# Transformer layer: windowed rotary cross-attention, layer norms and quantised feed-forward

A Trainium2 kernel in raw Bass, and a series of changes to it. Each change is traced through the code, then its result is given.

The kernel walks 16 blocks of 256 tokens through layer norm, projection, rotary embedding, windowed attention, output projection and residual, and then runs a quantised feed-forward part over 512-token tiles. Each fp32 operand of the projections is split into a leading part written by the Scalar engine and a remainder written by Vector or Pool, and the Tensor engine multiplies the parts. Every engine has its own instruction stream: a prologue for block 0, then one `step` per block that overlaps the projections of block b + 1 and the output work of block b - 1 with the attention of block b. SBUF buffers and the eight PSUM banks are shared by hand, so counted semaphores such as `w_hi_done`, `w_lo_done`, `rope_step`, `exp_done` and `onorm` are all that orders one engine against another.

## The inputs

The reference program's inputs, by name, type and shape:

~~~text
x: float32 [16, 256, 512]
ctx_1024: float32 [16, 256, 512]
L0_xattn_wq: float32 [512, 512]
L0_xattn_wk: float32 [512, 512]
L0_xattn_wv: float32 [512, 512]
L0_xattn_wo_w: float32 [512, 512]
L0_xattn_wo_b: float32 [512]
L0_ffn_W_in: float32 [512, 2048]
L0_ffn_b_in: float32 [2048]
L0_ffn_W_out: float32 [2048, 512]
L0_ffn_b_out: float32 [512]
~~~

## The kernel

This version passes the check below. Parts that the changes do not touch are left out, as marked.

~~~python
from contextlib import ExitStack
import numpy as np
import concourse.bass as bass
from concourse import mybir
ACT = mybir.ActivationFunctionType
ALU = mybir.AluOpType
AX_X = mybir.AxisListType.X
F32 = mybir.dt.float32
F32R = mybir.dt.float32r
BF16 = mybir.dt.bfloat16
F16 = mybir.dt.float16
I32 = mybir.dt.int32
ABSMAX = bass.bass_isa.ReduceOp.absmax
P = 128
NB, S, D = 16, 256, 512
H, DK = 16, 32
FF = 2048
TOK = NB * S
KC = D // P
NC4 = H // KC
WINDOW = 128
STACK = P // DK
MROW = 3 * DK
SLOTS = 8
HOT = DK + NC4 - 1
FC = FF // P
TT = 512
NT = TOK // TT
SUB = TT // P
KEPT = 2
SPILT = NT - KEPT
EPS = 1e-5
SCORE_SCALE = float(np.sqrt(DK))
CONSTS = 3
TABLES = 5
QMIN = 1e-8
MAGIC = 1.5 * 2.0 ** 23
NEG = float(np.finfo(np.float32).min)
LOADS = 8
RSQRT_SEED = float(0x5F3759DF)
LN_ST = 7
LN_SC = 14
def folded(a, axis):
    return np.concatenate(np.split(a, 2, axis)[:1] + [np.flip(np.split(a, 2, axis)[1], axis)], axis)
def constants():
# ... lines 46 to 55 left out
    hot = np.tile((np.arange(HOT) % NC4 == NC4 - 1).astype(np.float32), (P, 1))
# ... lines 57 to 62 left out
def build(nc, t):
# ... lines 64 to 66 left out
    x1_d = nc.dram_tensor("x1_scratch", [TOK, D], F32, kind="Internal").ap()
# ... lines 68 to 70 left out
    hid_d = nc.dram_tensor("hidden_scratch", [SPILT * FC, P, TT], F32, kind="Internal").ap()
    win_rows = t["winT"].rearrange("(j p) d -> j p d", p=P)
    wout_rows = t["wout"].rearrange("(j p) d -> j p d", p=P)
    with ExitStack() as ctx:
        def sem(name):
            return ctx.enter_context(nc.semaphore(name))
        def sb(name, shape, dt=F32, where=ctx):
            return where.enter_context(nc.sbuf_tensor(name, shape, dt))
# ... lines 79 to 153 left out
        pb.close()
        bank = [ctx.enter_context(nc.psum_tensor(f"bank{i}", [P, 512], F32)) for i in range(8)]
        ring = bank[0:2]
        third = [bank[i] for i in (0, 1, 6, 0, 1, 6, 0, 1, 0, 1, 2, 0, 1, 2, 0, 1)]
        before = [max([m for m in range(n) if third[m] is third[n]], default=None) for n in range(H)]
        kv_bank = bank[2:4]
        q_bank = bank[4:6]
        pv_bank = bank[6:8]
        den_bank = q_bank[1]
        c_in, rope_in, ident_in, b_out_in = sem("c_in"), sem("rope_in"), sem("ident_in"), sem("b_out_in")
        w_in = {n: sem("in_" + n) for n in ("wk", "wq", "wv", "wo")}
        wk_in = [w_in["wk"], sem("in_wk_second")]
        w_hi_done, w_lo_done, const_done, sel_done = sem("w_hi_done"), sem("w_lo_done"), sem("const_done"), sem("sel_done")
        ctx_in, xln_in, xres_in, win_in, x1_out = (sem(n) for n in ("ctx_in", "xln_in", "xres_in", "win_in", "x1_out"))
        ln1_moment, ln1_chain, ln1_norm = sem("ln1_moment"), sem("ln1_chain"), sem("ln1_norm")
        ln2_chain, y2_done, dmax_done, ln2_end = sem("ln2_chain"), sem("y2_done"), sem("dmax_done"), sem("ln2_end")
        xt_mm, xt_hi, xt_lo = sem("xt_mm"), sem("xt_hi"), sem("xt_lo")
        ot_hi, ot_lo = sem("ot_hi"), sem("ot_lo")
        c_hi, c_lo = sem("c_hi"), sem("c_lo")
        v_mm, o_mm, v_done = sem("v_mm"), sem("o_mm"), sem("v_done")
        qk_mm = {n: sem(n + "_mm") for n in ("q", "k")}
# ... lines 175 to 200 left out
        ROPE_OPS = 6
        WQ_OPS = 7
        WO_OPS = 8
        AHEAD = 2
        LN2_OPS = 6
        MAX_COPIES = 2
        STAGED = 16 * (STACK - 1)
        STACKS = {"k": k_st, "q": q_st}
        def steps(e, step):
            step(0, 0, False, False, True, True)
            step(1, 1, False, True, True, True)
            for b in range(2, NB - 2):
                step(b, b % 2, True, True, True, True)
            step(NB - 2, 0, True, True, True, False)
            step(NB - 1, 1, True, True, False, False)
        def wait(e, s, value):
            if isinstance(value, int) and value <= 0:
                return
            e.wait_ge(s, value)
        def chain(e, s, base, separate=False):
            n = [0]
            def link(ins):
                n[0] += 1
                ins.then_inc(s, 1)
                e.wait_ge(s, base + n[0])
                if separate:
                    apart(e)
            link.count = n
            return link
        def rsqrt_seed(dve, link, v, r):
            link(dve.tensor_scalar(r.bitcast(I32), v.bitcast(I32), 1, None, ALU.logical_shift_right))
            link(dve.tensor_scalar(r.bitcast(I32), r.bitcast(I32), -1.0, RSQRT_SEED, ALU.mult, ALU.add))
        def rsqrt(e, link, v, r, tmp):
            for _ in range(3):
                link(e.tensor_tensor(tmp, r, r, ALU.mult))
                yield
                link(e.tensor_tensor(tmp, tmp, v, ALU.mult))
                yield
                link(e.tensor_scalar(tmp, tmp, -0.5, 1.5, ALU.mult, ALU.add))
                yield
                link(e.tensor_tensor(r, r, tmp, ALU.mult))
                yield
        def apart(e):
            e.sem_inc(passed, 1)
# ... lines 245 to 251 left out
        def _(sp):
            def load_ctx(j):
                wait(sp, c_lo, KC * j)
                sp.dma_start(ctx_raw[:], ctx_cols[:, :, bass.ds(j * S, S)]).then_inc(ctx_in, 16)
            def load_xln(j):
                wait(sp, xt_mm, 2 * j)
                sp.dma_start(x_ln[:], x_rows[bass.ds(j, 1)].rearrange("o p s d -> p (o s) d")).then_inc(xln_in, 16)
# ... lines 259 to 263 left out
            def store_x1(j):
                sp.wait_ge(res_done, 2 * j + 2)
                sp.dma_start(x1_rows[bass.ds(j, 1)].rearrange("o p s d -> p (o s) d"), x_res[:]).then_inc(x1_out, 16)
            def load_win(j):
                wait(sp, wq_chain, WQ_OPS * j)
                sp.dma_start(w_raw[:], win_rows[bass.ds(j, 1)].rearrange("o p d -> p (o d)")).then_inc(win_in, 16)
            def stack_group(n, j, i):
                rows = slice(DK * i, DK * (i + 1))
                if i == 0:
                    sp.wait_ge(lo_done[n], KC * (j + 1))
                    apart(sp)
                wait(sp, st_mm, H * (j - 1) + KC * (i + 1))
                for r, part in enumerate({"k": (part_hi, part_lo, part_hi), "q": (part_hi, part_hi, part_lo)}[n]):
                    sp.dma_start(STACKS[n][DK * r:DK * (r + 1), KC * i:KC * (i + 1)].bitcast(F32),
                                 part[n][rows].bitcast(F32)).then_inc(stacked[n][i], 16)
            def stack_max(b):
                sp.wait_ge(mT_done, MAX_COPIES * (b + 1))
                for i in range(1, NC4):
                    sp.dma_start(q_st[MROW:P, KC * i:KC * (i + 1)].bitcast(F32),
                                 q_st[MROW:P, 0:KC].bitcast(F32)).then_inc(max_stacked[i - 1], 16)
            def load_xq(n, par):
                wait(sp, qt_mm, n - 1)
                sp.dma_start(xq[:, par], x1_tiles[bass.ds(n, 1)].rearrange("o p u d -> p (o u) d")).then_inc(b_in_sem[par], 16)
            wsrc = {n: t[n].rearrange("(c p) e -> p c e", p=P) for n in ("wk", "wq", "wv", "wo")}
            load_xln(0)
            sp.dma_start(ident[:], t["c_ident"]).then_inc(ident_in, 16)
            sp.dma_start(sel[:], t["c_sel"]).then_inc(ident_in, 16)
            sp.dma_start(weight_stage["wk"][:, :, 0:S], wsrc["wk"][:, :, 0:S]).then_inc(wk_in[0], 16)
            load_ctx(0)
            sp.dma_start(weight_stage["wk"][:, :, S:D], wsrc["wk"][:, :, S:D]).then_inc(wk_in[1], 16)
            sp.dma_start(weight_stage["wq"], wsrc["wq"]).then_inc(w_in["wq"], 16)
            sp.dma_start(rope[:].rearrange("p a b s -> p a (b s)"), t["c_rope"]).then_inc(rope_in, 16)
            sp.dma_start(weight_stage["wv"], wsrc["wv"]).then_inc(w_in["wv"], 16)
            sp.dma_start(mask[:], t["c_mask"]).then_inc(c_in, 16)
            sp.dma_start(hot[:], t["c_hot"]).then_inc(c_in, 16)
            sp.dma_start(pick[:], t["c_pick"]).then_inc(c_in, 16)
            sp.dma_start(wo_b[:], t["wo_b"]).then_inc(c_in, 16)
            sp.dma_start(b_in[:], t["b_in"]).then_inc(c_in, 16)
            load_xln(1)
            load_ctx(1)
            load_win(0)
            sp.wait_ge(w_lo_done, 3)
            sp.dma_start(weight_stage["wo"], wsrc["wo"]).then_inc(w_in["wo"], 16)
            def stack_part(n, i, r, part):
                sp.dma_start(STACKS[n][DK * r:DK * (r + 1), KC * i:KC * (i + 1)].bitcast(F32),
                             part[n][DK * i:DK * (i + 1)].bitcast(F32)).then_inc(stacked[n][i], 16)
            sp.wait_ge(hi_done["k"], 1)
            for i in range(NC4):
                stack_part("k", i, 0, part_hi)
                stack_part("k", i, 2, part_hi)
            sp.wait_ge(lo_done["k"], KC)
            for i in range(NC4):
                stack_part("k", i, 1, part_lo)
            sp.wait_ge(hi_done["q"], 1)
            for i in range(2):
                stack_part("q", i, 0, part_hi)
                stack_part("q", i, 1, part_hi)
            sp.wait_ge(lo_done["q"], KC)
            for i in range(2):
                stack_part("q", i, 2, part_lo)
            for i in range(2, NC4):
                stack_part("q", i, 0, part_hi)
                stack_part("q", i, 1, part_hi)
                stack_part("q", i, 2, part_lo)
            load_ctx(2)
            def step(b, has_o, has_proj, has_xt, has_next):
                if has_o:
                    load_xres(b - 1)
                if has_xt:
                    load_xln(b + 2)
                stack_max(b)
                if has_proj:
                    stack_group("k", b + 1, 0)
                    stack_group("k", b + 1, 1)
                    stack_group("q", b + 1, 0)
                    stack_group("q", b + 1, 1)
                    load_win(b + 1)
                if has_next:
                    load_ctx(b + 3)
                if has_proj:
                    stack_group("k", b + 1, 2)
                    stack_group("q", b + 1, 2)
                    stack_group("k", b + 1, 3)
                    stack_group("q", b + 1, 3)
                if has_o:
                    store_x1(b - 1)
            step(0, False, True, True, True)
            step(1, True, True, True, True)
            for b in range(2, NB - 4):
                step(b, True, True, True, True)
            for b in range(NB - 4, NB):
                if b == NB - 1:
                    sp.wait_ge(qk_mm["k"], 2 * NB)
                    load_xq(0, 0)
                    load_xq(1, 1)
                step(b, True, b + 1 < NB, b + 2 < NB, b + 3 < NB)
            load_xres(NB - 1)
            store_x1(NB - 1)
            sp.wait_ge(x1_out, 16 * NB)
            sp.wait_ge(a_done, 4)
            sp.dma_start(b_out[:], t["b_out"]).then_inc(b_out_in, 16)
            def load_wout(j, par):
                wait(sp, wo_chain, WO_OPS * (j - 1))
                sp.dma_start(wo_raw[:, par], wout_rows[bass.ds(j, 1)].rearrange("o p d -> p (o d)")).then_inc(wo_raw_in[par], 16)
            def store_hidden(n):
                for f in range(FC):
                    sp.wait_ge(gelu_done, FC * n + f + 1)
                    sp.dma_start(hid_d[bass.ds(FC * n + f, 1)].rearrange("o p t -> p (o t)"), h_ring[:, f % 4]).then_inc(h_out[f % 4], 16)
# ... lines 372 to 385 left out
            def load_xc(i, par, tile):
                wait(sp, qt_mm, NT)
                wait(sp, y_done, SUB * (i - 1))
                sp.dma_start(xq[:, par], x1_tiles[bass.ds(tile, 1)].rearrange("o p u d -> p (o u) d")).then_inc(xc_in[par], 16)
            def store_y(i, u, tile):
                sp.wait_ge(y_done, SUB * i + u + 1)
                sp.dma_start(out_tiles[tile, :, u], o_out[:, u % 2]).then_inc(y_out[u % 2], 16)
            def load_hidden(n, f):
                sp.dma_start(h_ring[:, f % LOADS], hid_d[FC * n + f]).then_inc(h_in[f % LOADS], 16)
            def tile_of(i):
                return SPILT + i if i < KEPT else i - KEPT
# ... lines 397 to 418 left out
        def _(pe):
# ... lines 420 to 424 left out
            def x_transposes(j, s):
                if s == 0:
                    pe.wait_ge(ln1_norm, 2 * j + 2)
                    wait(pe, wt_done, j - 1)
                    wait(pe, den_done, j - 1)
                    wait(pe, rope_step["q"], ROPE_OPS * j)
                for c in range(KC):
                    mm = pe.transpose(q_bank[s][:, c * P:(c + 1) * P], x_ln[:, s, c * P:(c + 1) * P], ident[:])
                mm.then_inc(xt_mm, 1)
# ... lines 434 to 441 left out
            def v_tile(j, s, chunks=range(KC)):
                if chunks[0] == 0:
                    pe.wait_ge(rope_step["k"], ROPE_OPS * (j + 1))
                for c in chunks:
                    tok = slice(s * P, (s + 1) * P)
                    mm = split3(kv_bank[s][:], (cT_hi[:, c, tok], cT_lo[:, c, tok]),
                                (w_hi["wv"][:, c], w_lo["wv"][:, c]), c == 0, c == KC - 1)
                if chunks[-1] == KC - 1:
                    mm.then_inc(v_mm, 1)
            def qk_tile(j, which, half):
                src = (t_hi, t_lo) if which == "q" else (cT_hi, cT_lo)
                if which == "k":
                    if half == 0:
                        pe.wait_ge(c_hi, j + 1)
                        pe.wait_ge(c_lo, KC * (j + 1))
                    wait(pe, res_done, 2 * (j - 2) + half - 1)
                    if half == 0:
                        wait(pe, exp_done, H * (j - 1) - 2)
                elif half == 0:
                    pe.wait_ge(xt_hi, 2 * j + 2)
                    pe.wait_ge(xt_lo, 2 * j + 2)
                dst = (kv_bank if which == "k" else q_bank)[half]
                w = "w" + which
                for a in range(2):
                    e = slice((2 * half + a) * P, (2 * half + a + 1) * P)
                    for c in range(KC):
                        mm = split3(dst[:, a * S:(a + 1) * S], (w_hi[w][:, c, e], w_lo[w][:, c, e]),
                                    (src[0][:, c], src[1][:, c]), c == 0, c == KC - 1)
                mm.then_inc(qk_mm[which], 1)
            def o_products(j, has_proj):
                for s in range(2):
                    tok = slice(s * P, (s + 1) * P)
                    pe.wait_ge(ot_hi, 2 * j + s + 1)
                    pe.wait_ge(ot_lo, 2 * j + s + 1)
                    if s == 0:
                        pe.wait_ge(w_lo_done, 5)
                    if has_proj:
                        pe.wait_ge(v_done, 2 * (j + 2) + s + 1)
                    else:
                        pe.wait_ge(res_done, 2 * j)
                    for c in range(KC):
                        parts = ((t_hi, "hi"), (t_hi, "lo"), (t_lo, "hi"))
                        for m, (part, w) in enumerate(parts):
                            mm = pe.matmul(kv_bank[s][:], part[:, c, tok], (w_hi if w == "hi" else w_lo)["wo"][:, c],
                                           start=c == 0 and m == 0, stop=c == KC - 1 and m == 2)
# ... lines 487 to 489 left out
            def scores(b, n):
                if n % KC == 0:
                    for name in ("k", "q"):
                        pe.wait_ge(stacked[name][n // KC], STAGED * (b + 1))
                if n < 2:
                    wait(pe, exp_done, H * b)
                else:
                    pe.wait_ge(max_done, 2 * (H * b + n - 1))
# ... lines 498 to 507 left out
            def scores_t(b, n, has_o):
# ... lines 509 to 518 left out
                if before[n] is not None:
                    pe.wait_ge(exp_done, H * b + before[n] + 1)
                for kb in range(2):
                    mm = pe.matmul(third[n][:, kb * S:(kb + 1) * S], k_st[:, n, kb * P:(kb + 1) * P],
                                   q_st[:, n], start=True, stop=True)
                mm.then_inc(st_mm, 1)
            def weighted(b, par, i, kb):
                if kb == 0:
                    pe.wait_ge(p_ready, H * b + KC * (i + 1))
                    if i == 0:
                        pe.wait_ge(v_done, 2 * (b + 1))
                        wait(pe, onorm, 2 * b)
                        pe.wait_ge(exp_done, H * b + 6)
                    elif i == 2:
                        pe.wait_ge(mT_done, MAX_COPIES * (b + 1))
                for c in range(KC):
                    n = KC * i + c
                    mm = pe.matmul(pv_bank[i // 2][DK * c:DK * (c + 1), (i % 2) * S:(i % 2 + 1) * S],
                                   v_sb[:, par, kb, n], probs[:, n % SLOTS, kb], start=kb == 0, stop=kb == 1)
                if kb == 1:
                    mm.then_inc(pv_mm, 1)
            def denominators(b, i, kb, has_proj):
# ... lines 541 to 556 left out
            def w_transposes(b, has_proj):
# ... lines 558 to 563 left out
                for c in range(KC):
                    mm = pe.transpose(dst[:, c * P:(c + 1) * P], w_q[:, c * P:(c + 1) * P], ident_b[:])
                mm.then_inc(wt_mm, 1)
            pe.wait_ge(ident_in, 32)
            pe.wait_ge(const_done, CONSTS)
            pe.wait_ge(w_lo_done, 1)
            qk_tile(0, "k", 0)
            x_transposes(0, 0)
            x_transposes(0, 1)
            pe.wait_ge(w_lo_done, 2)
            qk_tile(0, "k", 1)
            pe.wait_ge(w_lo_done, 3)
            qk_tile(0, "q", 0)
            qk_tile(0, "q", 1)
            pe.wait_ge(w_lo_done, 4)
            v_tile(0, 0)
            v_tile(0, 1)
            pe.wait_ge(sel_done, 1)
            LAG = 2 * KC - 1
            def step(b, par, has_c, has_o, has_proj, has_xt):
                tiles = [[] for _ in range(H // 2)]
                if has_proj:
                    tiles[0] += [lambda: qk_tile(b + 1, "k", 0)]
                    tiles[1] += [lambda: qk_tile(b + 1, "k", 1), lambda: x_transposes(b + 1, 0), lambda: x_transposes(b + 1, 1)]
                if has_o:
                    tiles[2] += [lambda: shares(b - 1)]
                if has_proj:
                    tiles[3] += [lambda: qk_tile(b + 1, "q", 0)]
                    tiles[4] += [lambda: qk_tile(b + 1, "q", 1)]
                    tiles[5] += [lambda: v_tile(b + 1, 0)]
                    tiles[6] += [lambda: v_tile(b + 1, 1, range(2))]
                    tiles[7] += [lambda: v_tile(b + 1, 1, range(2, KC))]
                for n in range(H):
                    scores(b, n)
                    if n % 2:
                        for tile in tiles[n // 2]:
                            tile()
                heavy = o_products(b - 1, has_proj) if has_o else iter(())
                def some(count):
                    for _ in range(count):
                        next(heavy, None)
                some(4)
                max_transposes(b)
                some(4)
                for n, count in enumerate((1, 2, 2, 3, 1, 1, 1, 0, 1, 1, 1, 0, 1, 1, 0, 0)):
                    scores_t(b, n, has_o)
                    some(count)
                    if n in (7, 11, 15):
                        clump(b, par, n // KC - 1, has_proj)
                assert next(heavy, "none") == "none"
                w_transposes(b, has_proj)
                clump(b, par, NC4 - 1, has_proj)
# ... lines 616 to 671 left out
        def _(act):
            def split_hi(which, j, src=roped):
                act.wait_ge(rope_step[which], ROPE_OPS * (j + 1))
                for i in range(NC4):
                    wait(act, stacked[which][i], STAGED * j)
                act.copy(part_hi[which][:], src[:]).then_inc(hi_done[which], 1)
            def ctx_hi(j):
                act.wait_ge(ctx_in, 16 * (j + 1))
                wait(act, v_mm, 2 * j)
                act.copy(cT_hi[:], ctx_raw[:]).then_inc(c_hi, 1)
            def norm1(j):
                act.wait_ge(ln1_chain, LN_SC * (j + 1))
                for s in range(2):
                    act.activation(x_ln[:, s], x_ln[:, s], ACT.Identity, bias=nmr[:, s:s + 1],
                                   scale=rstd[:, s:s + 1]).then_inc(ln1_norm, 1)
            def lead(src, s, done):
                act.copy(t_hi[:, :, s * P:(s + 1) * P], src[s][:].rearrange("p (c t) -> p c t", c=KC)).then_inc(done, 1)
            def xt_lead(j, s):
                act.wait_ge(xt_mm, 2 * j + s + 1)
                lead(q_bank, s, xt_hi)
            def oT_copy(j, half):
                act.wait_ge(pv_mm, NC4 * j + 2 * (half + 1))
                if half == 0:
                    wait(act, ot_lo, 2 * j)
                act.copy(oT[:, 2 * half:2 * half + 2].rearrange("p i t -> p (i t)"), pv_bank[half][:]).then_inc(oT_out, 1)
            def ot_lead(j, s, has_q):
                act.wait_ge(onorm, 2 * (j + 1))
                if s == 0 and has_q:
                    act.wait_ge(qk_mm["q"], 2 * (j + 3))
                tok = slice(s * P, (s + 1) * P)
                act.copy(t_hi[:, :, tok], oT[:, :, tok]).then_inc(ot_hi, 1)
            def v_copy(j, par, s):
                act.wait_ge(v_mm, 2 * j + s + 1)
                act.copy(v_sb[:, par, s], kv_bank[s][:].rearrange("p (h d) -> p h d", h=H)).then_inc(v_done, 1)
            def centre(j, s):
                act.wait_ge(ln2_chain, LN2_OPS * j + 3 * s + 2)
                if s == 0:
                    wait(act, dmax_done, 2 * j - 1)
                act.activation(rt[:, s].rearrange("p c t -> p (c t)"), x_res[:, s], ACT.Identity, bias=mv[:, 1, s, 0:1], scale=-1.0).then_inc(y2_done, 1)
            def max_copy(b, i, c=slice(0, KC)):
                act.wait_ge(mT_mm, b + 1)
                act.copy(q_st[MROW:P, KC * i + c.start:KC * i + c.stop, :],
                         pv_bank[1][MROW:P, 0:S].rearrange("p (o t) -> p o t", o=1).to_broadcast([P - MROW, c.stop - c.start, S])).then_inc(mT_done, 1)
            def softmax_exp(b, n):
                act.wait_ge(st_mm, H * b + n + 1)
                if n % KC == 0:
                    wait(act, den_mm, NC4 * b + n // KC - 1)
                act.activation(probs[:, n % SLOTS].rearrange("p k q -> p (k q)"), third[n][:], ACT.Exp,
                               scale=SCORE_SCALE).then_inc(exp_done, 1)
            def weight_hi(n):
                act.wait_ge(w_in[n], 16)
                act.copy(w_hi[n][:], weight_stage[n]).then_inc(w_hi_done, 1)
            def wk_hi(half):
                act.wait_ge(wk_in[half], 16)
                e = slice(half * S, (half + 1) * S)
                act.copy(w_hi["wk"][:, :, e], weight_stage["wk"][:, :, e]).then_inc(w_hi_done, 1)
            wk_hi(0)
            ctx_hi(0)
            norm1(0)
            wk_hi(1)
            weight_hi("wq")
            xt_lead(0, 0)
            xt_lead(0, 1)
            weight_hi("wv")
            act.wait_ge(ident_in, 32)
            act.copy(k_st[MROW:P], sel[MROW:P].rearrange("p (h o) -> p h o", o=1).to_broadcast([P - MROW, H, S])).then_inc(sel_done, 1)
            split_hi("k", 0, oT)
            weight_hi("wo")
            split_hi("q", 0)
            v_copy(0, 0, 0)
            v_copy(0, 0, 1)
            ctx_hi(1)
            def step(b, par, has_c, has_o, has_proj, has_xt):
                if has_proj:
                    norm1(b + 1)
                if has_proj:
                    xt_lead(b + 1, 0)
                    xt_lead(b + 1, 1)
                if has_proj:
                    split_hi("k", b + 1)
                if has_o:
                    ot_lead(b - 1, 0, has_proj)
                    ot_lead(b - 1, 1, has_proj)
                if has_proj:
                    v_copy(b + 1, 1 - par, 0)
                    v_copy(b + 1, 1 - par, 1)
                max_copy(b, 0, slice(0, 2))
                max_copy(b, 0, slice(2, KC))
                for n in range(H):
                    softmax_exp(b, n)
                    if n == 4 and has_proj:
                        split_hi("q", b + 1)
                    if n == 8 and has_xt:
                        ctx_hi(b + 2)
                    if n == 12:
                        oT_copy(b, 0)
                    if n == 13 and has_o:
                        centre(b - 1, 0)
                if has_o:
                    centre(b - 1, 1)
                oT_copy(b, 1)
                act.wait_ge(wt_mm, b + 1)
                act.copy(win_int[:, :, bass.ds(b * P, P)],
                         q_bank[0][:].bitcast(BF16)[:, 0:D].rearrange("p (c f) -> p c f", c=KC)).then_inc(wt_done, 1)
# ... lines 776 to 790 left out
            def lead(n, par):
                act.wait_ge(qt_mm, n + 1)
                for c in range(KC):
                    act.copy(qT_hi[:, par, c], bank[4 + c][:]).then_inc(qt_hi, 1)
            def tile_b(n, par, spilt, more):
                for f in range(FC):
# ... lines 797 to 852 left out
        def _(dve):
            def moments(link, src, which, s):
                link(dve.bn_stats(bn[:, which, s], src[:, s]))
                apart(dve)
                link(dve.bn_aggr(mv[:, which, s], bn[:, which, s]))
            def ln1_moments(j):
                dve.wait_ge(xln_in, 16 * (j + 1))
                wait(dve, ln1_chain, LN_SC * j)
                link = chain(dve, ln1_moment, LN_ST * j)
                moments(link, x_ln, 0, 0)
                moments(link, x_ln, 0, 1)
                wait(dve, ln1_norm, 2 * j)
                apart(dve)
                link(dve.tensor_scalar(veps[:], mv[:, 0, :, 1], EPS, None, ALU.add))
                rsqrt_seed(dve, link, veps[:], rstd[:])
                assert link.count[0] == LN_ST
# ... lines 869 to 873 left out
            def largest(j, s):
                dve.wait_ge(y2_done, 2 * j + s + 1)
                dve.tensor_reduce(dmax[:, bass.ds(2 * j + s, 1)], rt[:, s].rearrange("p c t -> p (c t)"), AX_X, ALU.max,
                                  apply_absolute_value=True).then_inc(dmax_done, 1)
# ... lines 878 to 889 left out
            def split_max(b):
                dve.wait_ge(max_done, 2 * H * (b + 1))
                dve.tensor_scalar(neg_max[:, :, MROW:MROW + H].bitcast(F32R), row_max[:], -1.0, None, ALU.mult).then_inc(msplit, 1)
                dve.wait_ge(msplit, 2 * b + 1)
                dve.scalar_tensor_tensor(out=neg_max[:, :, MROW + H:P].bitcast(F32R), in0=row_max[:], scalar=-1.0,
                                         in1=neg_max[:, :, MROW:MROW + H], op0=ALU.mult, op1=ALU.subtract).then_inc(msplit, 1)
            def rotate(j, which, half, dst=roped, first=False):
                base = ROPE_OPS * j + 3 * half
                a, b = (z[:].rearrange("p (c s) -> p c s", c=2) for z in (q_bank if which == "q" else kv_bank))
                cos, sin = rope[:, 0], rope[:, 1]
                s = rope_step[which]
                if half == 0:
                    dve.wait_ge(qk_mm[which], 2 * (j + 1))
                    if which == "k":
                        wait(dve, lo_done["q"], KC * j)
                        wait(dve, dmax_done, 2 * (j - 2))
                    elif not first:
                        dve.wait_ge(lo_done["k"], KC * (j + 1))
                dve.tensor_tensor(rt[:, 0], a, (cos, sin)[half], ALU.mult).then_inc(s, 1)
                dve.tensor_tensor(rt[:, 1], b, (sin, cos)[half], ALU.mult).then_inc(s, 1)
                dve.wait_ge(s, base + 2)
                dve.tensor_tensor(dst[:, 2 * half:2 * half + 2], rt[:, 0], rt[:, 1],
                                  (ALU.subtract, ALU.add)[half]).then_inc(s, 1)
                dve.wait_ge(s, base + 3)
            def rest(src, s, lead, count, done):
                dve.wait_ge(lead, count)
                tok = slice(s * P, (s + 1) * P)
                dve.tensor_tensor(t_lo[:, :, tok], src[s][:].rearrange("p (c t) -> p c t", c=KC),
                                  t_hi[:, :, tok].bitcast(F32), ALU.subtract).then_inc(done, 1)
            def xt_rest(j, s):
                rest(q_bank, s, xt_hi, 2 * j + s + 1, xt_lo)
            def invert(b):
                dve.wait_ge(den_mm, NC4 * (b + 1))
                wait(dve, share_mm, 2 * b)
                dve.reciprocal(den_r, den_bank[:, 0:S]).then_inc(den_done, 1)
            def normalise(b, half):
                dve.wait_ge(share_mm, 2 * b + half + 1)
                part = oT[:, 2 * half:2 * half + 2].rearrange("p i t -> p (i t)")
                dve.tensor_tensor(part, part, pv_bank[half][:], ALU.mult).then_inc(onorm, 1)
            def quantise_win(b):
                dve.wait_ge(win_in, 16 * (b + 1))
                link = chain(dve, wq_chain, WQ_OPS * b)
                link(dve.tensor_reduce(w_s[:, 0:1], w_raw[:], AX_X, ALU.max, apply_absolute_value=True))
                link(dve.tensor_scalar(w_s[:, 1:2], w_s[:, 0:1], QMIN, None, ALU.max))
                link(dve.reciprocal(w_s[:, 2:3], w_s[:, 1:2]))
                link(dve.tensor_scalar(w_s[:, 3:4], w_s[:, 2:3], 127.0, None, ALU.mult))
                link(dve.tensor_scalar(w_raw[:], w_raw[:], w_s[:, 3:4], MAGIC, ALU.mult, ALU.add))
                wait(dve, wt_mm, b)
                link(dve.tensor_scalar(w_q[:], w_raw[:], MAGIC, None, ALU.subtract))
                link(dve.tensor_copy(win_amax[:, bass.ds(b, 1)], w_s[:, 1:2]))
                assert link.count[0] == WQ_OPS
            ln1_moments(0)
            link = chain(dve, ln1_chain, 0)
            for _ in rsqrt(dve, link, veps[:], rstd[:], nt_t[:]):
                pass
            link(dve.tensor_tensor(nmr[:], mv[:, 0, :, 0], rstd[:], ALU.mult))
            link(dve.tensor_scalar(nmr[:], nmr[:], -1.0, None, ALU.mult))
            assert link.count[0] == LN_SC
            dve.memset(neg_max[:], 0.0).then_inc(const_done, 1)
            dve.memset(magic_c[:], MAGIC).then_inc(const_done, 1)
            dve.wait_ge(ident_in, 32)
            dve.tensor_copy(ident_b[:], ident[:]).then_inc(const_done, 1)
            dve.wait_ge(const_done, CONSTS)
            def weight_lo(i, n):
                dve.wait_ge(w_hi_done, i + 1)
                dve.tensor_tensor(w_lo[n][:], weight_stage[n], w_hi[n][:].bitcast(F32), ALU.subtract).then_inc(w_lo_done, 1)
            def ctx_rest(c):
                if c == 0:
                    dve.wait_ge(c_hi, 1)
                dve.tensor_tensor(cT_lo[:, c], ctx_raw[:, c], cT_hi[:, c].bitcast(F32), ALU.subtract).then_inc(c_lo, 1)
            def wk_rest(half):
                dve.wait_ge(w_hi_done, half + 1)
                e = slice(half * S, (half + 1) * S)
                dve.tensor_tensor(w_lo["wk"][:, :, e], weight_stage["wk"][:, :, e], w_hi["wk"][:, :, e].bitcast(F32),
                                  ALU.subtract).then_inc(w_lo_done, 1)
            def q_rest(c):
                if c == 0:
                    dve.wait_ge(hi_done["q"], 1)
                dve.tensor_tensor(part_lo["q"][:, c], roped[:, c], part_hi["q"][:, c].bitcast(F32), ALU.subtract).then_inc(lo_done["q"], 1)
            wk_rest(0)
            for c in range(KC):
                ctx_rest(c)
            wk_rest(1)
            weight_lo(2, "wq")
            xt_rest(0, 0)
            xt_rest(0, 1)
            dve.wait_ge(rope_in, 16)
            rotate(0, "k", 0, oT, True)
            rotate(0, "k", 1, oT, True)
            weight_lo(3, "wv")
            rotate(0, "q", 0, roped, True)
            rotate(0, "q", 1, roped, True)
            for c in range(KC):
                q_rest(c)
            dve.wait_ge(c_in, 16 * TABLES)
            ln1_moments(1)
            weight_lo(4, "wo")
            def step(b, par, has_c, has_o, has_proj, has_xt):
                between = {p: [] for p in range(H // 2)}
                if has_o:
                    between[0] += [lambda: invert(b - 1)]
                    between[5] += [lambda: normalise(b - 1, 0), lambda: normalise(b - 1, 1)]
                if has_proj:
                    between[2] += [lambda: xt_rest(b + 1, 0), lambda: xt_rest(b + 1, 1)]
                    between[3] += [lambda: rotate(b + 1, "k", 0)]
                    between[4] += [lambda: rotate(b + 1, "k", 1)]
                for n in range(H):
                    row_maxima(b, n)
                    if n % 2:
                        for work in between[n // 2]:
                            work()
                split_max(b)
                if has_proj:
                    rotate(b + 1, "q", 0)
                    rotate(b + 1, "q", 1)
                if has_o:
                    residual(b - 1, 0)
                    ln2_moments(b - 1, 0)
                quantise_win(b)
                if has_o:
                    residual(b - 1, 1)
                    ln2_moments(b - 1, 1)
                    largest(b - 1, 0)
                if has_xt:
                    ln1_moments(b + 2)
                if has_o:
                    largest(b - 1, 1)
            steps(dve, step)
            def ot_rest(j, s):
                dve.wait_ge(ot_hi, 2 * j + s + 1)
                tok = slice(s * P, (s + 1) * P)
                dve.tensor_tensor(t_lo[:, :, tok], oT[:, :, tok], t_hi[:, :, tok].bitcast(F32), ALU.subtract).then_inc(ot_lo, 1)
            invert(NB - 1)
            normalise(NB - 1, 0)
# ... lines 1024 to 1112 left out
            def integers(i, f):
                dve.wait_ge(hint_done, FC * i + f + 1)
                dve.tensor_scalar(h_int[:, f % 4], h_int[:, f % 4], MAGIC, wout_man[:, f:f + 1],
                                  ALU.subtract, ALU.mult).then_inc(g_done, 1)
            def result(i, par, u):
                if u == 0:
# ... lines 1119 to 1126 left out
            def tile_c(i, par, has_last, has_next):
                for f in range(FC):
# ... lines 1129 to 1132 left out
                    dve.wait_ge(ghi_done, FC * i + f + 1)
                    dve.tensor_tensor(g_lo[:, f % 4], h_int[:, f % 4], g_hi[:, f % 4], ALU.subtract).then_inc(glo_done, 1)
                    if f in (2, 4, 6, 8) and has_last:
                        result(i - 1, 1 - par, f // 2 - 1)
# ... lines 1137 to 1147 left out
        def _(pool):
            def split_lo(which, j, quarter, src=roped):
                c = quarter
                if quarter == 0:
                    pool.wait_ge(hi_done[which], j + 1)
                pool.tensor_tensor(part_lo[which][:, c], src[:, c], part_hi[which][:, c].bitcast(F32), ALU.subtract).then_inc(lo_done[which], 1)
            def ctx_lo(j, quarter):
                c = quarter
                if quarter == 0:
                    pool.wait_ge(c_hi, j + 1)
                pool.tensor_tensor(cT_lo[:, c], ctx_raw[:, c], cT_hi[:, c].bitcast(F32), ALU.subtract).then_inc(c_lo, 1)
            def ot_rest(j, s):
                pool.wait_ge(ot_hi, 2 * j + s + 1)
                tok = slice(s * P, (s + 1) * P)
                pool.tensor_tensor(t_lo[:, :, tok], oT[:, :, tok], t_hi[:, :, tok].bitcast(F32), ALU.subtract).then_inc(ot_lo, 1)
            def bias_x(j):
                pool.wait_ge(xres_in, 16 * (j + 1))
                for s in range(2):
                    pool.tensor_tensor(x_res[:, s], x_res[:, s], wo_b[:], ALU.add).then_inc(xres_b, 1)
            def ln1_scale(j):
                pool.wait_ge(ln1_moment, LN_ST * (j + 1))
                link = chain(pool, ln1_chain, LN_SC * j, separate=True)
                apart(pool)
                for _ in rsqrt(pool, link, veps[:], rstd[:], nt_t[:]):
                    yield
                link(pool.tensor_tensor(nmr[:], mv[:, 0, :, 0], rstd[:], ALU.mult))
                yield
                link(pool.tensor_scalar(nmr[:], nmr[:], -1.0, None, ALU.mult))
                assert link.count[0] == LN_SC
                yield
            def band(b, n):
                pool.wait_ge(exp_done, H * b + n + 1)
                apart(pool)
                far = probs[:, n % SLOTS].rearrange("p k q -> p (k q)")[:, P:3 * P].rearrange("p (o q) -> p o q", o=2)
                pool.affine_select(out=far, in_=far, compare_op=ALU.is_ge, fill=0.0, base=1 - P,
                                   pattern=[[0, 2], [1, P]], channel_multiplier=1).then_inc(p_ready, 1)
            for c in range(KC):
                split_lo("k", 0, c, oT)
            for c in range(KC):
                ctx_lo(1, c)
            def step(b, par, has_c, has_o, has_proj, has_xt):
                if has_proj:
                    for _ in ln1_scale(b + 1):
                        pass
                if has_o:
                    bias_x(b - 1)
                if has_proj:
                    for c in range(KC):
                        split_lo("k", b + 1, c)
                if has_o:
                    ot_rest(b - 1, 0)
                    ot_rest(b - 1, 1)
                for n in range(H):
                    band(b, n)
                    if 4 <= n < 8 and has_proj:
                        split_lo("q", b + 1, n - 4)
                    if n in (8, 9, 10, 11) and has_xt:
                        ctx_lo(b + 2, n - 8)
# ... lines 1206 to 1213 left out
            pool.partition_all_reduce(tiny[:, 1:2], tiny[:, 0:1], P, ABSMAX).then_inc(cset_pool, 1)
            pool.wait_ge(b_out_in, 16)
            def bias_tile(i, par):
                pool.wait_ge(xc_in[par], 8 * i + (16 if par == 0 else 8))
# ... lines 1218 to 1222 left out
_WEIGHTS = {"wq": "L0_xattn_wq", "wk": "L0_xattn_wk", "wv": "L0_xattn_wv", "wo": "L0_xattn_wo_w"}
def kernel(**inputs):
# ... lines 1225 to 1232 left out
    arrays["wo_b"] = np.tile(a["L0_xattn_wo_b"], (P, 1))
# ... lines 1234 to 1236 left out
    arrays["b_out"] = np.tile(a["L0_ffn_b_out"], (P, 1))
# ... lines 1238 to 1240 left out
    t = {n: nc.dram_tensor("in_" + n, v.shape, mybir.dt.from_np(v.dtype), kind="ExternalInput").ap()
         for n, v in arrays.items()}
    t["out"] = nc.dram_tensor("out_0", (TOK, D), F32, kind="ExternalOutput").ap()
# ... lines 1244 to 1247 left out
~~~

## The check

Each version is built for the chip and then run in the instruction-level simulator with its race detector on. The run must end, and the outputs must be finite and agree with the reference within bounds. A version can fail by a data race (a PSUM bank conflict among them), a semaphore race, a deadlock, NaN or inf, wrong values, a read of memory that it has not written, or a refusal by the build. The simulator fills memory that was never written with NaN and refuses most reads of bytes that still belong to an earlier tile.

## Change 1, to the kernel above

~~~diff
--- before.py
+++ after.py
@@ -474,7 +474,7 @@
                     pe.wait_ge(ot_hi, 2 * j + s + 1)
                     pe.wait_ge(ot_lo, 2 * j + s + 1)
                     if s == 0:
-                        pe.wait_ge(w_lo_done, 5)
+                        pe.wait_ge(w_lo_done, 4)
                     if has_proj:
                         pe.wait_ge(v_done, 2 * (j + 2) + s + 1)
                     else:
~~~

The change lowers the `w_lo_done` count that `o_products` waits for before its first tile from 5 to 4. Two things are to be checked: whether the write of `w_lo["wo"]` by `weight_lo(4, "wo")` is ordered before the first `o_products` matmul that reads it, and whether the copy into `w_hi["wo"]` is ordered before that same matmul.

The prologue already has `pe.wait_ge(w_lo_done, 4)` ahead of `v_tile(0, 0)`, so the lowered wait holds nothing back. Vector increments `w_lo_done` five times, and `weight_lo(4, "wo")` is the fifth. The first `o_products` call is for j = 0, in step 1. It still has `pe.wait_ge(ot_hi, 2 * j + s + 1)`, which asks for 1. `ot_lead(0, 0)` gives that count after `act.wait_ge(onorm, 2 * (j + 1))`, so after both `normalise` calls for block 0.

Those calls stand in Vector's step 1, behind `weight_lo(4, "wo")` and all of step 0, which includes own-result waits such as `dve.wait_ge(msplit, 2 * b + 1)`. The write of `w_lo["wo"]` therefore precedes the matmul.

For `w_hi["wo"]`, the Scalar engine's fifth increment is `weight_hi("wo")`. `weight_lo(4, "wo")` begins with `dve.wait_ge(w_hi_done, i + 1)`, which is 5, so the copy ends before the remainder starts, and the same chain carries it to the matmul.

Verdict: it passes the check.

Result: the version passed the check.

## Change 2, to the kernel above

~~~diff
--- before.py
+++ after.py
@@ -721,17 +721,10 @@
             def weight_hi(n):
                 act.wait_ge(w_in[n], 16)
                 act.copy(w_hi[n][:], weight_stage[n]).then_inc(w_hi_done, 1)
-            def wk_hi(half):
-                act.wait_ge(wk_in[half], 16)
-                e = slice(half * S, (half + 1) * S)
-                act.copy(w_hi["wk"][:, :, e], weight_stage["wk"][:, :, e]).then_inc(w_hi_done, 1)
-            wk_hi(0)
+            weight_hi("wk")
             ctx_hi(0)
+            weight_hi("wq")
             norm1(0)
-            wk_hi(1)
-            weight_hi("wq")
-            xt_lead(0, 0)
-            xt_lead(0, 1)
             weight_hi("wv")
             act.wait_ge(ident_in, 32)
             act.copy(k_st[MROW:P], sel[MROW:P].rearrange("p (h o) -> p h o", o=1).to_broadcast([P - MROW, H, S])).then_inc(sel_done, 1)
~~~

The change has the Scalar engine's prologue copy `wk` with one `weight_hi("wk")`, moves `weight_hi("wq")` ahead of `norm1(0)`, and drops both `wk_hi` calls and both `xt_lead` calls for block 0. Two things are to be checked: whether both halves of `weight_stage["wk"]` have landed before they are read, and whether `xt_hi` and `w_hi_done` reach every count that other engines wait for.

SP loads `weight_stage["wk"]` in two pieces. Columns 0 to 255 count on `wk_in[0]`, columns 256 to 511 on `wk_in[1]`, and the second piece is issued behind `load_ctx(0)`. The line `wk_in = [w_in["wk"], sem("in_wk_second")]` makes `w_in["wk"]` the first piece's semaphore only.

`weight_hi("wk")` waits for `w_in["wk"]` at 16 and then copies all 512 columns. With `wk_hi` gone, this copy does not wait for `in_wk_second`. It is the Scalar engine's first instruction, released while the second piece is still behind the context load, so half of what it reads has never been written.

The semaphores fail too, but later. `xt_rest(0, 0)` needs `xt_hi` at 1; the remaining `xt_lead` calls sit in `step`, behind `split_hi("k", 0, oT)`, which needs `rope_step["k"]` at 6 from rotations queued behind `xt_rest(0, 0)`. That is a circle. `w_hi_done` also ends at 4 while `weight_lo(4, "wo")` asks for 5. The unwritten read comes first and stops the version.

Verdict: it reads memory that it has not written, or goes out of bounds.

Result: the version read memory that it had not written, or went out of bounds.

~~~text
RuntimeError: Attempt to read data for sbuf tensor v_sb (id: 35) accessed memory that's partially uninitialized
~~~

## Change 3, on top of change 1

~~~diff
--- before.py
+++ after.py
@@ -32,7 +32,7 @@
 EPS = 1e-5
 SCORE_SCALE = float(np.sqrt(DK))
 CONSTS = 3
-TABLES = 5
+TABLES = 6
 QMIN = 1e-8
 MAGIC = 1.5 * 2.0 ** 23
 NEG = float(np.finfo(np.float32).min)
@@ -160,9 +160,8 @@
         q_bank = bank[4:6]
         pv_bank = bank[6:8]
         den_bank = q_bank[1]
-        c_in, rope_in, ident_in, b_out_in = sem("c_in"), sem("rope_in"), sem("ident_in"), sem("b_out_in")
+        c_in, ident_in, b_out_in = sem("c_in"), sem("ident_in"), sem("b_out_in")
         w_in = {n: sem("in_" + n) for n in ("wk", "wq", "wv", "wo")}
-        wk_in = [w_in["wk"], sem("in_wk_second")]
         w_hi_done, w_lo_done, const_done, sel_done = sem("w_hi_done"), sem("w_lo_done"), sem("const_done"), sem("sel_done")
         ctx_in, xln_in, xres_in, win_in, x1_out = (sem(n) for n in ("ctx_in", "xln_in", "xres_in", "win_in", "x1_out"))
         ln1_moment, ln1_chain, ln1_norm = sem("ln1_moment"), sem("ln1_chain"), sem("ln1_norm")
@@ -288,12 +287,11 @@
             load_xln(0)
             sp.dma_start(ident[:], t["c_ident"]).then_inc(ident_in, 16)
             sp.dma_start(sel[:], t["c_sel"]).then_inc(ident_in, 16)
-            sp.dma_start(weight_stage["wk"][:, :, 0:S], wsrc["wk"][:, :, 0:S]).then_inc(wk_in[0], 16)
+            sp.dma_start(weight_stage["wk"], wsrc["wk"]).then_inc(w_in["wk"], 16)
             load_ctx(0)
-            sp.dma_start(weight_stage["wk"][:, :, S:D], wsrc["wk"][:, :, S:D]).then_inc(wk_in[1], 16)
-            sp.dma_start(weight_stage["wq"], wsrc["wq"]).then_inc(w_in["wq"], 16)
-            sp.dma_start(rope[:].rearrange("p a b s -> p a (b s)"), t["c_rope"]).then_inc(rope_in, 16)
-            sp.dma_start(weight_stage["wv"], wsrc["wv"]).then_inc(w_in["wv"], 16)
+            for n in ("wq", "wv"):
+                sp.dma_start(weight_stage[n], wsrc[n]).then_inc(w_in[n], 16)
+            sp.dma_start(rope[:].rearrange("p a b s -> p a (b s)"), t["c_rope"]).then_inc(c_in, 16)
             sp.dma_start(mask[:], t["c_mask"]).then_inc(c_in, 16)
             sp.dma_start(hot[:], t["c_hot"]).then_inc(c_in, 16)
             sp.dma_start(pick[:], t["c_pick"]).then_inc(c_in, 16)
@@ -570,12 +568,11 @@
             qk_tile(0, "k", 0)
             x_transposes(0, 0)
             x_transposes(0, 1)
+            qk_tile(0, "k", 1)
             pe.wait_ge(w_lo_done, 2)
-            qk_tile(0, "k", 1)
-            pe.wait_ge(w_lo_done, 3)
             qk_tile(0, "q", 0)
             qk_tile(0, "q", 1)
-            pe.wait_ge(w_lo_done, 4)
+            pe.wait_ge(w_lo_done, 3)
             v_tile(0, 0)
             v_tile(0, 1)
             pe.wait_ge(sel_done, 1)
@@ -721,22 +718,17 @@
             def weight_hi(n):
                 act.wait_ge(w_in[n], 16)
                 act.copy(w_hi[n][:], weight_stage[n]).then_inc(w_hi_done, 1)
-            def wk_hi(half):
-                act.wait_ge(wk_in[half], 16)
-                e = slice(half * S, (half + 1) * S)
-                act.copy(w_hi["wk"][:, :, e], weight_stage["wk"][:, :, e]).then_inc(w_hi_done, 1)
-            wk_hi(0)
+            weight_hi("wk")
             ctx_hi(0)
+            weight_hi("wq")
             norm1(0)
-            wk_hi(1)
-            weight_hi("wq")
-            xt_lead(0, 0)
-            xt_lead(0, 1)
             weight_hi("wv")
             act.wait_ge(ident_in, 32)
             act.copy(k_st[MROW:P], sel[MROW:P].rearrange("p (h o) -> p h o", o=1).to_broadcast([P - MROW, H, S])).then_inc(sel_done, 1)
+            xt_lead(0, 0)
+            xt_lead(0, 1)
+            weight_hi("wo")
             split_hi("k", 0, oT)
-            weight_hi("wo")
             split_hi("q", 0)
             v_copy(0, 0, 0)
             v_copy(0, 0, 1)
@@ -939,12 +931,6 @@
                 link(dve.tensor_copy(win_amax[:, bass.ds(b, 1)], w_s[:, 1:2]))
                 assert link.count[0] == WQ_OPS
             ln1_moments(0)
-            link = chain(dve, ln1_chain, 0)
-            for _ in rsqrt(dve, link, veps[:], rstd[:], nt_t[:]):
-                pass
-            link(dve.tensor_tensor(nmr[:], mv[:, 0, :, 0], rstd[:], ALU.mult))
-            link(dve.tensor_scalar(nmr[:], nmr[:], -1.0, None, ALU.mult))
-            assert link.count[0] == LN_SC
             dve.memset(neg_max[:], 0.0).then_inc(const_done, 1)
             dve.memset(magic_c[:], MAGIC).then_inc(const_done, 1)
             dve.wait_ge(ident_in, 32)
@@ -957,33 +943,20 @@
                 if c == 0:
                     dve.wait_ge(c_hi, 1)
                 dve.tensor_tensor(cT_lo[:, c], ctx_raw[:, c], cT_hi[:, c].bitcast(F32), ALU.subtract).then_inc(c_lo, 1)
-            def wk_rest(half):
-                dve.wait_ge(w_hi_done, half + 1)
-                e = slice(half * S, (half + 1) * S)
-                dve.tensor_tensor(w_lo["wk"][:, :, e], weight_stage["wk"][:, :, e], w_hi["wk"][:, :, e].bitcast(F32),
-                                  ALU.subtract).then_inc(w_lo_done, 1)
-            def q_rest(c):
-                if c == 0:
-                    dve.wait_ge(hi_done["q"], 1)
-                dve.tensor_tensor(part_lo["q"][:, c], roped[:, c], part_hi["q"][:, c].bitcast(F32), ALU.subtract).then_inc(lo_done["q"], 1)
-            wk_rest(0)
+            weight_lo(0, "wk")
             for c in range(KC):
                 ctx_rest(c)
-            wk_rest(1)
-            weight_lo(2, "wq")
+            weight_lo(1, "wq")
+            weight_lo(2, "wv")
             xt_rest(0, 0)
             xt_rest(0, 1)
-            dve.wait_ge(rope_in, 16)
+            dve.wait_ge(c_in, 16 * TABLES)
             rotate(0, "k", 0, oT, True)
             rotate(0, "k", 1, oT, True)
-            weight_lo(3, "wv")
             rotate(0, "q", 0, roped, True)
             rotate(0, "q", 1, roped, True)
-            for c in range(KC):
-                q_rest(c)
-            dve.wait_ge(c_in, 16 * TABLES)
             ln1_moments(1)
-            weight_lo(4, "wo")
+            weight_lo(3, "wo")
             def step(b, par, has_c, has_o, has_proj, has_xt):
                 between = {p: [] for p in range(H // 2)}
                 if has_o:
@@ -1181,8 +1154,11 @@
                 far = probs[:, n % SLOTS].rearrange("p k q -> p (k q)")[:, P:3 * P].rearrange("p (o q) -> p o q", o=2)
                 pool.affine_select(out=far, in_=far, compare_op=ALU.is_ge, fill=0.0, base=1 - P,
                                    pattern=[[0, 2], [1, P]], channel_multiplier=1).then_inc(p_ready, 1)
-            for c in range(KC):
-                split_lo("k", 0, c, oT)
+            for _ in ln1_scale(0):
+                pass
+            for which, src in (("k", oT), ("q", roped)):
+                for c in range(KC):
+                    split_lo(which, 0, c, src)
             for c in range(KC):
                 ctx_lo(1, c)
             def step(b, par, has_c, has_o, has_proj, has_xt):
~~~

The change handles `wk` whole, counts the rope load on `c_in`, gives block 0's `ln1_scale` and query `split_lo` to Pool, and reorders the prologues. Two things are to be checked: whether every `w_hi_done`, `w_lo_done` and `c_in` wait names the count its data needs, and whether the prologues, with `weight_hi("wo")` ahead of `split_hi("k", 0, oT)`, contain no cycle of waits.

Scalar increments `w_hi_done` for wk, wq, wv, wo, in that order, and `weight_lo(0, "wk")` to `weight_lo(3, "wo")` wait for 1 to 4. `w_lo_done` thus means wk at 1, wq at 2, wv at 3, wo at 4. The Tensor engine waits for 1 before both key tiles, 2 before the query tiles, 3 before `v_tile(0, 0)` and 4 in `o_products`. `c_in` receives rope, mask, hot, pick, `wo_b` and `b_in`: 6 × 16 = 96, which is `16 * TABLES`. Each count covers its data.

Vector's `ln1_moments(0)` frees Pool's `ln1_scale(0)`, whose 14 links free `norm1(0)`, and the transposes then free both `xt_lead` calls. `weight_hi("wo")` needs SP's load, which needs `w_lo_done` at 3; `weight_lo(2, "wv")` stands ahead of `xt_rest(0, 0)` and waits only for Scalar's third weight copy.

`split_hi("k", 0, oT)` needs `rope_step["k"]` at 6. Those rotations need `xt_rest`, whose `xt_lead` calls are already behind Scalar. Pool's query `split_lo` brings `lo_done["q"]` to 4 for SP. No wait points back, so the prologues finish.

Verdict: it passes the check.

Result: the version passed the check.

## Change 4, on top of change 3

~~~diff
--- before.py
+++ after.py
@@ -300,29 +300,13 @@
             load_xln(1)
             load_ctx(1)
             load_win(0)
+            sp.wait_ge(w_lo_done, 2)
+            sp.dma_start(weight_stage["wo"], wsrc["wo"]).then_inc(w_in["wo"], 16)
             sp.wait_ge(w_lo_done, 3)
-            sp.dma_start(weight_stage["wo"], wsrc["wo"]).then_inc(w_in["wo"], 16)
-            def stack_part(n, i, r, part):
-                sp.dma_start(STACKS[n][DK * r:DK * (r + 1), KC * i:KC * (i + 1)].bitcast(F32),
-                             part[n][DK * i:DK * (i + 1)].bitcast(F32)).then_inc(stacked[n][i], 16)
-            sp.wait_ge(hi_done["k"], 1)
             for i in range(NC4):
-                stack_part("k", i, 0, part_hi)
-                stack_part("k", i, 2, part_hi)
-            sp.wait_ge(lo_done["k"], KC)
+                stack_group("k", 0, i)
             for i in range(NC4):
-                stack_part("k", i, 1, part_lo)
-            sp.wait_ge(hi_done["q"], 1)
-            for i in range(2):
-                stack_part("q", i, 0, part_hi)
-                stack_part("q", i, 1, part_hi)
-            sp.wait_ge(lo_done["q"], KC)
-            for i in range(2):
-                stack_part("q", i, 2, part_lo)
-            for i in range(2, NC4):
-                stack_part("q", i, 0, part_hi)
-                stack_part("q", i, 1, part_hi)
-                stack_part("q", i, 2, part_lo)
+                stack_group("q", 0, i)
             load_ctx(2)
             def step(b, has_o, has_proj, has_xt, has_next):
                 if has_o:
@@ -526,7 +510,6 @@
                     if i == 0:
                         pe.wait_ge(v_done, 2 * (b + 1))
                         wait(pe, onorm, 2 * b)
-                        pe.wait_ge(exp_done, H * b + 6)
                     elif i == 2:
                         pe.wait_ge(mT_done, MAX_COPIES * (b + 1))
                 for c in range(KC):
~~~

The change stages block 0 through `stack_group`, loads `wo` once `w_lo_done` reaches 2, and removes the `exp_done` wait from `weighted`. Two things are to be checked: whether the bytes of `weight_stage["wo"]` are free at that count, and whether every `softmax_exp` read of `bank[6]` through `third` is ordered before `weighted` writes `pv_bank[0]`.

At `w_lo_done` 2, `weight_lo(0, "wk")` and `weight_lo(1, "wq")` have run, each behind its own `w_hi_done` count, so both stages are fully read. The kernel at the top loads wo in that same state: its count 3 is two wk halves and wq, with wv unread. The wo bytes are free.

`third` holds `bank[6]` at n = 2 and n = 5, and `pv_bank = bank[6:8]` makes `pv_bank[0]` that same bank. `softmax_exp(b, 5)` reads all of it and is the sixth `exp_done` increment of its block. In block 0, `weighted` at i = 0 waits for `p_ready` at 4, which `band(0, 3)` gives after four exponentials, and for `v_done` at 2; the `onorm` target is 0 and skipped. `scores_t(0, 7)` takes `bank[1]`, last used at n = 4, and asks for `exp_done` at 5.

These waits therefore guarantee a count of 5, not the sixth. The first matmul of `weighted` writes `bank[6]`, partitions 0 to 31, unordered against the Scalar read of n = 5. The Trainium skill, page "PSUM — Partial Sum Buffer", calls that a collision the hardware does not arbitrate.

Verdict: it fails with a data race.

Result: the version failed with a data race.

~~~text
PsumBankConflict: PSUM bank conflict (core 0): PE WRITE(bank6) and the earlier Activation READ(bank6) both use PSUM bank 6, partitions 0-31, and nothing orders them: the earlier instruction is Activation instruction #31 and engine PE is only synchronized with Activation instructions through #29. Two engines may not access one 2048-byte PSUM bank within the same 32-partition quadrant at the same time, reads included and whether or not their bytes overlap (here partitions 0-127 on Activation and 0-31 on PE): the bank is one single-ported RAM per partition and the hardware does not arbitrate. On trn2 the NEFF runs to completion and NRT reports TRAINIUM_NC_ERROR_TYPE_PSUM_COLLISION (NRT_EXEC_COMPLETED_WITH_ERR, code 1004), a colliding read can return corrupted data and a colliding Activation or DVE write is mostly dropped; measured for every pairing of a PE write, an Activation read or write and a DVE read or write in one block, clean across quadrants and across banks. Order the two with a semaphore wait, or put them on different banks. (neuron-cc's scheduler fences such pairs, in a pass concourse does not run; Tile serializes the accesses to each PSUM bank.)
[cut]
~~~

## Change 5, on top of change 1

~~~diff
--- before.py
+++ after.py
@@ -570,12 +570,11 @@
             qk_tile(0, "k", 0)
             x_transposes(0, 0)
             x_transposes(0, 1)
+            qk_tile(0, "k", 1)
             pe.wait_ge(w_lo_done, 2)
-            qk_tile(0, "k", 1)
-            pe.wait_ge(w_lo_done, 3)
             qk_tile(0, "q", 0)
             qk_tile(0, "q", 1)
-            pe.wait_ge(w_lo_done, 4)
+            pe.wait_ge(w_lo_done, 3)
             v_tile(0, 0)
             v_tile(0, 1)
             pe.wait_ge(sel_done, 1)
~~~

The change moves `qk_tile(0, "k", 1)` ahead of the Tensor engine's second `w_lo_done` wait and lowers the counts before the block 0 query and `v_tile` work to 2 and 3. Two things are to be checked: whether the second half of `w_lo["wk"]` is written before `qk_tile(0, "k", 1)` reads it, and whether `w_lo["wv"]` is written before `v_tile(0, 0)` reads it.

Vector increments `w_lo_done` in the order `wk_rest(0)`, `wk_rest(1)`, `weight_lo(2, "wq")`, `weight_lo(3, "wv")`. When `qk_tile(0, "k", 1)` now starts, the Tensor engine has waited for 1 only. With half = 1 the tile skips the `c_hi` and `c_lo` waits, and its `res_done` target is 2 * (0 - 2) + 1 - 1 = -4, so `wait` returns at once.

What the Tensor engine knows of Scalar comes from `x_transposes(0, 0)`, which asked for `ln1_norm` at 2. Scalar's order is `wk_hi(0)`, `ctx_hi(0)`, two `norm1(0)` activations, then `wk_hi(1)`. The copy of columns 256 to 511 into `w_hi["wk"]` is the fifth instruction and lies past that point. The tile's first columns are (2 * 1 + 0) * 128 = 256 onward, so its matmul reads `w_hi["wk"]` against an unordered write, and `w_lo["wk"]` likewise.

`v_tile(0, 0)` is a second fault: count 3 is wq, and its `rope_step["k"]` wait of 6 ends just ahead of `weight_lo(3, "wv")` on Vector. The key tile stands earlier in the Tensor stream, so its race is met first.

Verdict: it fails with a data race.

Result: the version failed with a data race.

~~~text
RaceCondition: Single-core race (core 0)
READ(wk_hi) without proper synchronization with prior op WRITE(wk_hi) which is Activation instruction #5, but this READ is only synchronized with Activation instructions through #4.
Prior Instruction I-9369 : ACT TensorCopy wait:S[in_wk_second]>=16 out=[dt.float32r@wk_hi_set+256:[[2048, 128], [512, 4], [1, 256]]] in=[dt.float32@v_sb_set+256:[[2048, 128], [512, 4], [1, 256]]]  update:S[w_hi_done]++1
Current Instruction I-1621 :  PE Matmult out=[dt.float32@bank3_set:[[512, 128], [1, 256]]] in=[dt.float32r@cT_hi_set:[[1024, 128], [1, 256]], dt.float32r@wk_hi_set+256:[[2048, 128], [1, 128]]] start_tensor_calc=True stop_tensor_calc=False tile_size=(128, 128) tile_position=(0, 0) 
~~~

## Change 6, on top of change 3

~~~diff
--- before.py
+++ after.py
@@ -300,29 +300,13 @@
             load_xln(1)
             load_ctx(1)
             load_win(0)
+            sp.wait_ge(w_lo_done, 2)
+            sp.dma_start(weight_stage["wo"], wsrc["wo"]).then_inc(w_in["wo"], 16)
             sp.wait_ge(w_lo_done, 3)
-            sp.dma_start(weight_stage["wo"], wsrc["wo"]).then_inc(w_in["wo"], 16)
-            def stack_part(n, i, r, part):
-                sp.dma_start(STACKS[n][DK * r:DK * (r + 1), KC * i:KC * (i + 1)].bitcast(F32),
-                             part[n][DK * i:DK * (i + 1)].bitcast(F32)).then_inc(stacked[n][i], 16)
-            sp.wait_ge(hi_done["k"], 1)
             for i in range(NC4):
-                stack_part("k", i, 0, part_hi)
-                stack_part("k", i, 2, part_hi)
-            sp.wait_ge(lo_done["k"], KC)
+                stack_group("k", 0, i)
             for i in range(NC4):
-                stack_part("k", i, 1, part_lo)
-            sp.wait_ge(hi_done["q"], 1)
-            for i in range(2):
-                stack_part("q", i, 0, part_hi)
-                stack_part("q", i, 1, part_hi)
-            sp.wait_ge(lo_done["q"], KC)
-            for i in range(2):
-                stack_part("q", i, 2, part_lo)
-            for i in range(2, NC4):
-                stack_part("q", i, 0, part_hi)
-                stack_part("q", i, 1, part_hi)
-                stack_part("q", i, 2, part_lo)
+                stack_group("q", 0, i)
             load_ctx(2)
             def step(b, has_o, has_proj, has_xt, has_next):
                 if has_o:
@@ -931,6 +915,12 @@
                 link(dve.tensor_copy(win_amax[:, bass.ds(b, 1)], w_s[:, 1:2]))
                 assert link.count[0] == WQ_OPS
             ln1_moments(0)
+            link = chain(dve, ln1_chain, 0)
+            for _ in rsqrt(dve, link, veps[:], rstd[:], nt_t[:]):
+                pass
+            link(dve.tensor_tensor(nmr[:], mv[:, 0, :, 0], rstd[:], ALU.mult))
+            link(dve.tensor_scalar(nmr[:], nmr[:], -1.0, None, ALU.mult))
+            assert link.count[0] == LN_SC
             dve.memset(neg_max[:], 0.0).then_inc(const_done, 1)
             dve.memset(magic_c[:], MAGIC).then_inc(const_done, 1)
             dve.wait_ge(ident_in, 32)
~~~

The change stages block 0 through `stack_group`, loads `wo` once `w_lo_done` reaches 2, and adds a block 0 `rsqrt` chain on `ln1_chain` to the Vector prologue. Two things are to be checked: whether `ln1_chain`, `rstd`, `nmr` and `nt_t` have one ordered writer for block 0, and whether the bytes of `weight_stage["wo"]` are free at that `w_lo_done` count.

In the version it starts from, Pool's prologue opens with `ln1_scale(0)`: `pool.wait_ge(ln1_moment, LN_ST * (j + 1))`, which is 7, then 14 linked operations on `veps`, `rstd`, `nt_t` and `nmr`, each raising `ln1_chain`. The added Vector lines run the same 12 `rsqrt` operations and two for `nmr`, on the same tensors and semaphore, straight after `ln1_moments(0)`.

The count of 7 covers exactly the seven links of `ln1_moments(0)`. Vector's eighth operation is `link(e.tensor_tensor(tmp, r, r, ALU.mult))` with `tmp` = `nt_t`. Pool's first operation is that same line, also writing `nt_t`. Pool has waited for seven Vector operations, not eight, and Vector does not wait for Pool before its own write, so the two writes are unordered. Both chains wait from base 0 on one semaphore, so either engine's increments can satisfy the other's links, and block 0 would raise it to 28.

The wo load holds: at `w_lo_done` 2 the copies and remainders of wk and wq are done, the state in which the kernel at the top issues it. The version breaks at `nt_t`.

Verdict: it fails with a data race.

Result: the version failed with a data race.

~~~text
RaceCondition: Single-core race (core 0)
WRITE(nt_t) without proper synchronization with prior op WRITE(nt_t) which is DVE instruction #8, but this WRITE is only synchronized with DVE instructions through #7.
Prior Instruction I-11737 : DVE TensorTensor wait:S[ln1_moment]>=7 out=[dt.float32@nt_t_set:[[2, 128], [1, 2]]] in=[dt.float32@rstd_set:[[2, 128], [1, 2]], dt.float32@rstd_set:[[2, 128], [1, 2]]] op=AluOpType.mult  update:S[ln1_chain]++1
Current Instruction I-15860 :  PL TensorTensor out=[dt.float32@nt_t_set:[[2, 128], [1, 2]]] in=[dt.float32@rstd_set:[[2, 128], [1, 2]], dt.float32@rstd_set:[[2, 128], [1, 2]]] op=AluOpType.mult  update:S[ln1_chain]++1
~~~

## Change 7, on top of change 3

~~~diff
--- before.py
+++ after.py
@@ -160,8 +160,9 @@
         q_bank = bank[4:6]
         pv_bank = bank[6:8]
         den_bank = q_bank[1]
-        c_in, ident_in, b_out_in = sem("c_in"), sem("ident_in"), sem("b_out_in")
+        c_in, rope_in, ident_in, b_out_in = sem("c_in"), sem("rope_in"), sem("ident_in"), sem("b_out_in")
         w_in = {n: sem("in_" + n) for n in ("wk", "wq", "wv", "wo")}
+        wk_in = [w_in["wk"], sem("in_wk_second")]
         w_hi_done, w_lo_done, const_done, sel_done = sem("w_hi_done"), sem("w_lo_done"), sem("const_done"), sem("sel_done")
         ctx_in, xln_in, xres_in, win_in, x1_out = (sem(n) for n in ("ctx_in", "xln_in", "xres_in", "win_in", "x1_out"))
         ln1_moment, ln1_chain, ln1_norm = sem("ln1_moment"), sem("ln1_chain"), sem("ln1_norm")
@@ -300,29 +301,13 @@
             load_xln(1)
             load_ctx(1)
             load_win(0)
+            sp.wait_ge(w_lo_done, 2)
+            sp.dma_start(weight_stage["wo"], wsrc["wo"]).then_inc(w_in["wo"], 16)
             sp.wait_ge(w_lo_done, 3)
-            sp.dma_start(weight_stage["wo"], wsrc["wo"]).then_inc(w_in["wo"], 16)
-            def stack_part(n, i, r, part):
-                sp.dma_start(STACKS[n][DK * r:DK * (r + 1), KC * i:KC * (i + 1)].bitcast(F32),
-                             part[n][DK * i:DK * (i + 1)].bitcast(F32)).then_inc(stacked[n][i], 16)
-            sp.wait_ge(hi_done["k"], 1)
             for i in range(NC4):
-                stack_part("k", i, 0, part_hi)
-                stack_part("k", i, 2, part_hi)
-            sp.wait_ge(lo_done["k"], KC)
+                stack_group("k", 0, i)
             for i in range(NC4):
-                stack_part("k", i, 1, part_lo)
-            sp.wait_ge(hi_done["q"], 1)
-            for i in range(2):
-                stack_part("q", i, 0, part_hi)
-                stack_part("q", i, 1, part_hi)
-            sp.wait_ge(lo_done["q"], KC)
-            for i in range(2):
-                stack_part("q", i, 2, part_lo)
-            for i in range(2, NC4):
-                stack_part("q", i, 0, part_hi)
-                stack_part("q", i, 1, part_hi)
-                stack_part("q", i, 2, part_lo)
+                stack_group("q", 0, i)
             load_ctx(2)
             def step(b, has_o, has_proj, has_xt, has_next):
                 if has_o:
~~~

The change declares `rope_in` and the `wk_in` list, stages block 0 through `stack_group`, and loads `wo` once `w_lo_done` reaches 2. Two things are to be checked: whether the bytes of `weight_stage["wo"]` are free at that count, and whether `stack_group` for block 0 reads finished `part_hi` and `part_lo` and brings each `stacked` semaphore to `STAGED`.

`weight_lo(0, "wk")` raises `w_lo_done` to 1 and `weight_lo(1, "wq")` to 2, after `w_hi_done` 1 and 2. At 2, copy and remainder have both read wk and wq, and wv alone is unread. The kernel at the top, stated to pass, issues the wo load at count 3, there two wk halves and wq, before `weight_lo(3, "wv")`. The wo bytes thus need no more than wk and wq finished, and they are free at 2.

For block 0, `stack_group` waits for `lo_done[n]` at 4 when i = 0. Pool's four `split_lo` quarters give that, and the first waits for `hi_done[which]` at 1, so `part_hi` and `part_lo` are both complete. The `st_mm` target, -16 + 4 * (i + 1), is at most 0 and skipped. Three loads of 16 bring each `stacked[n][i]` to 48, which is `STAGED`.

`split_hi("k", 0, oT)` stands behind `weight_hi("wo")`, but SP issues that load before its first `lo_done` wait, so no circle forms. The rope load counts on `c_in` and wk on `w_in["wk"]`, so the two added semaphores gate neither load.

Verdict: it passes the check.

Result: the version passed the check.
